# A change to a kernel

A Trainium2 kernel in raw Bass for eight cores. Each change is traced through the code before it is run; then its result is given, and at the end why.

## The inputs

The reference program's inputs, by name, type and shape, before any split over the cores:

~~~text
L0_attn_hidden_states: float32 [4, 4096, 1024]
L0_attn_norm_w: float32 [1024]
L0_attn_in_proj_w: float32 [4384, 1024]
L0_attn_conv_w: float32 [2304, 4]
L0_attn_conv_b: float32 [2304]
L0_attn_dt_bias: float32 [32]
L0_attn_A_log: float32 [32]
L0_attn_D: float32 [32]
L0_attn_ssm_norm_w: float32 [2048]
L0_attn_out_proj_w: float32 [1024, 2048]
L0_attn_post_norm_w: float32 [1024]
L0_attn_gate_w: float32 [2752, 1024]
L0_attn_up_w: float32 [2752, 1024]
L0_attn_down_w: float32 [1024, 2752]
L0_ffn_w_gate: int32 [3072, 1024]
L0_ffn_w_up: int32 [3072, 1024]
L0_ffn_w_down: int32 [1024, 3072]
~~~

## The kernel

This version passes the check below. Parts that the changes do not touch are left out, as marked.

~~~python
import contextlib
import numpy as np
import ml_dtypes
import concourse.bass as bass
import concourse.mybir as mybir
from concourse.bass_utils import run_bass_kernel_spmd
F32 = mybir.dt.float32
BF16 = mybir.dt.bfloat16
I32 = mybir.dt.int32
AF = mybir.ActivationFunctionType
ALU = mybir.AluOpType
AX = mybir.AxisListType
T = 2048
NTIL = T // 128
Q = 128
NCH = T // Q
NH, HPD, DS = 32, 64, 128
DM, DIN, CONV_DIM, DIP = 1024, 2048, 2304, 4384
NDC = DM // 128
NCC = CONV_DIM // 128
INTER1, INTER2 = 2752, 3072
DIPR = DIP + 64
EPS_LN, EPS_RMS = 1e-5, 1e-6
CW = 2052
SCL = 1.0 / 127.0
FCONST_VALS = [1e-5, 1e-6, 1.0, 0.0, -1.0, 1e-11]
OFF = {}
def _mk_off():
    o = 0
    for name, nbytes in [
            ("c_postw", 2048), ("c_ident", 256), ("c_fconst", 64), ("h_ssq", 128),
            ("c_dtb", 32), ("c_A", 32), ("c_mask", 256), ("c_identf", 512), ("c_smask", 32),
            ("c_convw", 320), ("c_convb", 96), ("c_dcol", 64), ("c_ssmcol", 64), ("nwcol", 32),
            ("pads", 128), ("mv", 256), ("bst", 128), ("av", 128), ("rO", 64), ("nA", 64),
# ... lines 35 to 41 left out
def ts(i, n=128):
    return slice(i * n, (i + 1) * n)
def build():
    nc = bass.Bass("TRN2", target_bir_lowering=False)
    es = contextlib.ExitStack()
    def din(name, shape, dtype=F32):
        return nc.dram_tensor(name, shape, dtype, kind="ExternalInput").ap()
    def dint(name, shape, dtype=F32):
        return nc.dram_tensor(name, shape, dtype, kind="Internal").ap()
# ... lines 51 to 64 left out
    out = nc.dram_tensor("out", [T, DM], F32, kind="ExternalOutput").ap()
# ... lines 66 to 72 left out
    arena = es.enter_context(nc.sbuf_tensor("ARENA", [128, OFF["END"]], mybir.dt.uint8))
    abase = nc.lookup_mloc(arena).addr
    P0 = es.enter_context(nc.psum_tensor("P0", [128, 2048], F32))
    P1 = es.enter_context(nc.psum_tensor("P1", [128, 1024], F32))
    PT = es.enter_context(nc.psum_tensor("PT", [128, 1024], BF16))
    PS = es.enter_context(nc.psum_tensor("PS", [128, 512], F32))
    def cv(name, off, shape, dtype):
        return nc.alloc_sbuf_tensor_at(name, shape, dtype, offset=abase + off)
    def sem(name):
        return es.enter_context(nc.semaphore(name))
    c_postw = cv("c_postw", OFF["c_postw"], [128, DM], BF16)
    c_dtb = cv("c_dtb", OFF["c_dtb"], [96, 1], F32)
    c_A = cv("c_A", OFF["c_A"], [96, 1], F32)
    c_mask = cv("c_mask", OFF["c_mask"], [128, 128], BF16)
    c_dcol = cv("c_dcol", OFF["c_dcol"], [128, 16], F32)
    c_ssmcol = cv("c_ssmcol", OFF["c_ssmcol"], [128, 16], F32)
    c_ident = cv("c_ident", OFF["c_ident"], [128, 128], BF16)
    c_identf = cv("c_identf", OFF["c_identf"], [128, 128], F32)
    c_smask = cv("c_smask", OFF["c_smask"], [128, 1], F32)
# ... lines 92 to 96 left out
    nwcol = cv("nwcol_s", OFF["nwcol"], [128, NDC], F32)
    consts = ((c_fconst, fconst_h), (c_ident, ident_b_h), (c_dtb, dtb_bc), (c_A, alog_bc),
              (nwcol, nwcol_h), (c_convw, conv_w), (c_convb, conv_b), (c_identf, ident_f_h),
              (c_smask, smask_h), (c_mask, mask_h), (c_dcol, dcol_h), (c_ssmcol, ssmcol_h))
    NKL = len(consts)
    k_ld, k_exp = sem("k_ld"), sem("k_exp")
    PC = (3, 7, 11, 15)
# ... lines 104 to 131 left out
    sfx = [cv(f"sfx{q}", OFF["sfx"] + q * 128, [32, 32], F32) for q in range(2)]
    ring = [P0[:, 0:1024], P0[:, 1024:2048]]
    XT = [PS[:, :].bitcast(BF16), P1[:, 0:512].bitcast(BF16)]
    PB = P1[:, 512:1024]
# ... lines 136 to 144 left out
    UN = {u: n for n, u in enumerate(order)}
# ... lines 146 to 168 left out
    with nc.Block() as block:
# ... lines 170 to 199 left out
        def _(e):
# ... lines 201 to 207 left out
            for w, n, s_ in ((Wb, 352, w_l[4]), (Wx[0], 512, w_l[0]), (Wx[1], 512, w_l[1]),
                             (Wx[2], 512, w_l[2]), (Wx[3], 512, w_l[3])):
                e.wait_ge(s_, 16)
                for dc in range(NDC):
                    mm = e.tensor_scalar(w[:, ts(dc, n)], w[:, ts(dc, n)], nwcol[:, dc:dc + 1], None,
                                         ALU.mult)
                mm.then_inc(w_sc, 1)
            def pad_out(f, n):
                e.wait_ge(b_rel, n + 1)
                e.tensor_copy(pads[:, 3 * f:3 * f + 3], raw[seq0.index(f) % 3][:, T:T + 3]
                              ).then_inc(b_pd, 1)
            for f in seq0:
# ... lines 220 to 222 left out
                if 8 <= f <= 15:
                    for m in (2 * (f - 8), 2 * (f - 8) + 1):
# ... lines 225 to 227 left out
                        e.tensor_scalar(xbf[:, :], stg[(32 + m) % 3][:, :], mv[:, 32 + 2 * m:33 + 2 * m],
                                        rO[:, m:m + 1], ALU.subtract, ALU.mult).then_inc(o_xn, 1)
            for f in range(18):
                if f == 0:
# ... lines 232 to 243 left out
            for g in range(4):
                e.wait_ge(z_l[g], 16)
                for dc in range(NDC):
                    mm = e.tensor_scalar(Wx[g][:, ts(dc, 512)], Wx[g][:, ts(dc, 512)],
                                         nwcol[:, dc:dc + 1], None, ALU.mult)
                mm.then_inc(w_sc, 1)
        @block.tensor
        def _(e):
            def u_rhs(own, tg, dc):
                return bass.AP(u_own if own else u_pre, tg * 4 * DM + dc * 128,
                               [[NTIL * DM, 128], [DM, 4], [1, 128]])
            def take(key):
                n = UN[key]
                if n >= 2:
                    e.wait_ge(b_rel, n - 1)
                if n - 2 in (UN[(0, "dt", 0, 0)], UN[(0, "dt", 0, 1)]):
                    e.wait_ge(b_dr, n - 1)
                if n - 2 in (UN[(1, "dt", 0, 0)], UN[(1, "dt", 0, 1)]):
                    e.wait_ge(b_dr, 2 + n - 1 - UN[(1, "dt", 0, 0)])
                return ring[n % 2]
# ... lines 264 to 286 left out
            def conv(f, h):
                pr = take((0, "cv", f, h))
                r = raw[seq0.index(f) % 3]
                e.wait_ge(b_rel, UN[(0, "raw", f, 1)] + 1)
                if f == PC[0]:
                    e.wait_ge(b_dg, 1)
                for q in range(2):
                    for k in range(4):
                        o = h * 1024 + q * 512 + k
                        mm = e.matmul(pr[:, ts(q, 512)], dgc[:, ts(PC.index(f) * 4 + k)],
                                      r[:, o:o + 512], start=(k == 0), stop=(k == 3))
                mm.then_inc(b_mm, 1)
            def ready(f):
                if f in PC:
                    e.wait_ge(b_rel, UN[(0, "cv", f, 1)] + 1)
                else:
                    e.wait_ge(b_si, n_sil[(0, f)])
            def xt(s, a):
                f = seq0[s]
                if a == 0:
                    ready(f)
                if s:
                    e.wait_ge(b_xw, 2 * (s - 1) + a + 1)
                for c in range(8):
                    mm = e.transpose(XT[a][:, ts(c)], sil[s % 3][:, ts(8 * a + c)], c_ident[:, :])
                mm.then_inc(b_xt, 1)
            def state(s):
                f = seq0[s]
                if s >= 2:
                    e.wait_ge(b_h, s - 1)
                else:
                    e.wait_ge(b_dv, 31)
                for c in range(NCH):
                    if c % 8 == 0:
                        e.wait_ge(b_xw, 2 * s + c // 8 + 1)
                    mm = e.matmul(PB[:, 0:128], Btp[:, ts(c)], xwp[c // 8][:, ts(c % 8)],
                                  start=(c == 0), stop=(c == NCH - 1))
                mm.then_inc(b_S, 1)
            def norm_pre(i):
                e.wait_ge(a_u, i + 1)
                if i:
                    e.wait_ge(a_ev, i)
                for dc in range(NDC):
                    mm = e.transpose(PT[:, ts(dc)], ubf[i % 2][:, ts(dc)], c_ident[:, :])
                mm.then_inc(a_tr, 1)
            def norm_own(m, which):
                if which == 0:
                    e.wait_ge(o_u, m + 1)
                    if m:
                        e.wait_ge(o_ev, m)
                else:
                    e.wait_ge(o_xn, m + 1)
                    e.wait_ge(a_ev, 17 + m)
                src = xbf if which else ubf[m % 2]
                for dc in range(NDC):
                    mm = e.transpose(PT[:, ts(dc)], src[:, ts(dc)], c_ident[:, :])
                mm.then_inc(a_tr, 1)
            e.wait_ge(k_ld, 16 * NKL)
# ... lines 345 to 408 left out
        def _(e):
            def stats(L):
                b = bst[L % 2]
                e.wait_ge(a_x[L % 3], 16 * (L // 3 + 1))
                if L >= 2:
                    e.wait_ge(a_ag, L - 1)
                for q in range(2):
                    e.bn_stats(b[:, ts(q, 6)], stg[L % 3][:, ts(q, 512)]).then_inc(a_st, 1)
                e.wait_ge(a_st, 2 * (L + 1))
                e.bn_aggr(mv[:, 2 * L:2 * L + 2], b[:, :]).then_inc(a_ag, 1)
            def norm_pre(i):
                e.wait_ge(a_ln, 2 * (i + 1))
                if i >= 2:
                    e.wait_ge(a_tr, i - 1)
                e.tensor_scalar(ubf[i % 2][:, :], stg[i % 3][:, :], mv[:, 2 * i:2 * i + 1],
                                av[:, i:i + 1], ALU.subtract, ALU.mult).then_inc(a_u, 1)
            def conv(own, f):
                n = n_cv[(own, f)]
# ... lines 427 to 436 left out
                for k in range(4):
                    wk = c_convw[:, f * 4 + k:f * 4 + k + 1]
                    for h in range(2):
                        xs = src[:, o0 + k + h * 1024:o0 + k + h * 1024 + 1024]
                        d = a[:, ts(h, 1024)]
                        if k == 0:
                            e.tensor_scalar(d, xs, wk, None, ALU.mult).then_inc(b_cv, 1)
                        else:
                            e.wait_ge(b_cv, 8 * n + 2 * (k - 1) + h + 1)
                            e.scalar_tensor_tensor(d, xs, wk, d, ALU.mult, ALU.add).then_inc(b_cv, 1)
            def dt_relu(own):
                for h in range(2):
                    n = UN[(own, "dt", 0, h)]
                    e.wait_ge(b_mm, n + 1)
                    e.wait_ge(b_rel, n + 1)
                    e.tensor_scalar(Db[0:96, ts(h, 1024)], ring[n % 2][0:96, :], c_dtb[:, 0:1], 0.0,
                                    ALU.add, ALU.max).then_inc(b_dr, 1)
            def xw_half(s, a):
# ... lines 455 to 463 left out
                e.tensor_tensor(bass.AP(xwp[a], 0, o),
                                xp.rearrange("p (c h q) -> p c h q", c=8, h=2),
                                bass.AP(dtwp, a * 8 * NH + 2 * f, [[NCH * NH, 128], [NH, 8], [1, 2], [0, 64]]),
                                ALU.mult).then_inc(b_xw, 1)
            e.wait_ge(k_ld, 16 * NKL)
            for q in range(3):
# ... lines 470 to 477 left out
            for p, f in enumerate(PC):
                mm = e.tensor_tensor(bass.AP(dgc, p * 512, [[len(PC) * 512, 128], [128, 4], [1, 128]]),
                                     bass.AP(c_ident, 0, [[128, 128], [0, 4], [1, 128]]),
                                     bass.AP(c_convw, 4 * f, [[NCC * 4, 128], [1, 4], [0, 128]]),
                                     ALU.mult)
            mm.then_inc(b_dg, 1)
            dt_relu(0)
# ... lines 485 to 491 left out
            e.wait_ge(b_dv, 1)
            e.tensor_scalar(Da[0:32, :], Db[0:32, :], c_A[0:32, 0:1], None, ALU.mult).then_inc(b_dv, 1)
            e.wait_ge(b_dv, 2)
            for c in range(NCH):
                e.tensor_tensor_scan(Da[0:32, ts(c)], Da[0:32, ts(c)], Da[0:32, ts(c)], 0.0, ALU.add,
                                     ALU.min).then_inc(b_dv, 1)
            e.wait_ge(b_dv, 18)
            e.tensor_copy(sfx[0][:, 0:16], bass.AP(Da, Q - 1, [[T, 32], [Q, NCH]])).then_inc(b_dv, 1)
# ... lines 500 to 508 left out
            e.wait_ge(b_da, 4)
            e.tensor_tensor(Da[0:32, :], Da[0:32, :], Db[0:32, :], ALU.mult).then_inc(b_dv, 1)
            for j in range(20):
                if j < 16 and j not in PC:
# ... lines 513 to 523 left out
                if j == 7:
                    e.wait_ge(o_ln, 4)
                    e.wait_ge(a_ag, 32)
                    mean = bass.AP(mv, 32, [[64, 128], [2, NTIL]])
                    e.scalar_tensor_tensor(nA[:, :], mean, -1.0, av[:, 16:32], ALU.mult,
                                           ALU.mult).then_inc(o_n, 1)
                    e.scalar_tensor_tensor(nR[:, :], mean, -1.0, rO[:, :], ALU.mult,
                                           ALU.mult).then_inc(o_n, 1)
                if j == 16:
                    dt_relu(1)
# ... lines 534 to 538 left out
            e.wait_ge(b_dv, 32)
            e.tensor_scalar(Da[0:96, :], Db[0:96, :], c_A[:, 0:1], None, ALU.mult).then_inc(b_dv, 1)
            for f in range(3, 18):
                conv(1, f)
        @block.scalar
        def _(e):
            def evac(own, f, h):
# ... lines 546 to 554 left out
                else:
# ... lines 556 to 563 left out
                    dst = raw[s % 3][:, 3 + h * 1024:3 + (h + 1) * 1024]
                e.activation(dst, ring[n % 2], AF.Copy).then_inc(b_rel, 1)
            def silu(own, f):
                n = n_cv[(own, f)]
                e.wait_ge(b_cv, 8 * (n + 1))
                if own:
                    dst = xbc[:, f * CW + 3:f * CW + 3 + T]
                else:
                    s = seq0.index(f)
                    if s >= 3:
                        e.wait_ge(b_xt, 2 * (s - 2))
                    dst = sil[s % 3][:, :]
                e.activation(dst, acc[n % 2][:, :], AF.Silu, bias=c_convb[:, f:f + 1]).then_inc(b_si, 1)
            def silu_pe(f, h):
                n, s = UN[(0, "cv", f, h)], seq0.index(f)
                e.wait_ge(b_mm, n + 1)
                if h == 0:
                    e.wait_ge(b_xt, 2 * (s - 2))
                e.activation(sil[s % 3][:, ts(h, 1024)], ring[n % 2], AF.Silu,
                             bias=c_convb[:, f:f + 1]).then_inc(b_rel, 1)
            def dt_abs(own):
                for h in range(2):
                    n = UN[(own, "dt", 0, h)]
                    e.wait_ge(b_mm, n + 1)
                    e.activation(Da[0:96, ts(h, 1024)], ring[n % 2][0:96, :], AF.Abs,
                                 bias=c_dtb[:, 0:1]).then_inc(b_rel, 1)
            def dt_log(own):
                k = 4 * own
                e.wait_ge(b_rel, UN[(own, "dt", 0, 1)] + 1)
                e.activation(Da[0:96, :], Da[0:96, :], AF.Exp, scale=-1.0).then_inc(b_da, 1)
                e.wait_ge(b_da, k + 1)
                e.activation(Da[0:96, :], Da[0:96, :], AF.Ln, bias=1.0).then_inc(b_da, 2)
            def norm_scale(ln_out, var, n_ln, bias, scale, s_):
                e.activation(ln_out, var, AF.Ln, bias=bias, scale=scale).then_inc(s_, 1)
                e.wait_ge(s_, n_ln)
                e.activation(ln_out, ln_out, AF.Exp, scale=-0.5).then_inc(s_, 1)
# ... lines 600 to 603 left out
            e.wait_ge(k_exp, 1)
            e.activation(c_A[:, :], c_A[:, :], AF.Copy, scale=-1.0).then_inc(k_exp, 1)
            for i in range(NTIL + 1):
                if i < NTIL:
# ... lines 608 to 610 left out
                if i:
                    e.wait_ge(a_tr, i)
                    e.activation(u_pre[:, ts(i - 1, DM)], PT[:, :], AF.Copy).then_inc(a_ev, 1)
            def norm_out(m):
                e.wait_ge(a_tr, 16 + 2 * m + 1)
                e.activation(u_own[:, ts(m, DM)], PT[:, :], AF.Copy).then_inc(a_ev, 1)
            def norm_out_ffn(m):
                e.wait_ge(a_tr, 16 + 2 * m + 2)
                if m >= 2:
                    e.wait_ge(o_st[m % 2], 16 * (m // 2))
                e.activation(xnT[m % 2][:, :], PT[:, :], AF.Copy).then_inc(o_ev, 1)
            def norm_in(m):
                e.wait_ge(a_x[(32 + m) % 3], 16 * ((32 + m) // 3 + 1))
                e.wait_ge(a_tr, 16 + max(0, 2 * (m - 2) + 1))
                e.activation(ubf[m % 2][:, :], stg[(32 + m) % 3][:, :], AF.Identity,
                             bias=nA[:, m:m + 1], scale=av[:, 16 + m:17 + m]).then_inc(o_u, 1)
# ... lines 627 to 630 left out
            e.wait_ge(b_ct, 1)
            e.activation(pads[:, 51:54], PB[:, 125:128], AF.Copy).then_inc(b_cp, 1)
            evac(0, 0, 0)
            evac(0, 0, 1)
# ... lines 635 to 640 left out
            for j in range(2, 20):
# ... lines 642 to 657 left out
                if j >= 4:
                    e.wait_ge(b_S, j - 3)
                    e.activation(Hst[:, ts(j - 4)], PB[:, 0:128], AF.Copy,
                                 scale=c_smask[:, 0:1]).then_inc(b_h, 1)
                if 9 <= j <= 16:
                    norm_out_ffn(m + 1)
                if j == 7:
                    e.wait_ge(a_ag, 32)
                    var = bass.AP(mv, 33, [[64, 128], [2, NTIL]])
                    norm_scale(av[:, 16:32], var, 1, 1e-11, 1.0 + EPS_RMS, o_ln)
                    norm_scale(rO[:, :], var, 3, EPS_LN, 1.0, o_ln)
                    e.wait_ge(o_n, 2)
                if 8 <= j <= 15:
                    norm_in(2 * (j - 8))
                    norm_in(2 * (j - 8) + 1)
                if j == 16:
                    dt_abs(1)
                if j > 16:
                    evac(1, j - 17, 0)
                    evac(1, j - 17, 1)
            dt_log(1)
            for f in range(3, 18):
                evac(1, f, 0)
                evac(1, f, 1)
                silu(1, f - 3)
            for v in range(2 * NTIL):
                g, i = divmod(v, NTIL)
                n = UN[(1, "z", i, g)]
                e.wait_ge(b_mm, n + 1)
                if v >= 4:
                    e.wait_ge(b_zo[v % 4], 16 * (v // 4))
                e.activation(zst[v % 4][:, :], ring[n % 2], AF.Silu).then_inc(b_rel, 1)
                if v in (1, 3, 5):
                    silu(1, 15 + v // 2)
    def phase_scan():
        so = OFF["R_S"] + 8192
        x_tok = [cv(f"s_x{p}", so + p * 4096, [128, DIN], BF16) for p in range(2)]
        xw = cv("s_xw", so + 8192, [128, DIN], BF16)
        E = [cv(f"s_E{q}", so + 12288 + q * 2048 if q < 3 else OFF["lamT"], [128, 1024], BF16)
             for q in range(4)]
        Rl = [cv(f"s_R{p}", so + 18432 + p * 8192, [128, NH * Q], BF16) for p in range(2)]
        Ll = cv("s_L", so + 34816, [128, T], BF16)
        pd = cv("s_pd", so + 38912, [128, NCH * 64], F32)
        H_bf = cv("s_Hb", so + 43008, [128, DIN], BF16)
        G = cv("s_G", so + 47104, [128, NCH * Q], BF16)
        B_tok = cv("s_B", so + 51200, [128, NCH * DS], BF16)
        xn_t = [cv(f"s_xn{p}", so + 55296 + p * 4096, [128, DM], F32) for p in range(2)]
        diagD = cv("s_dD", so + 63488, [128, DIN], BF16)
        y3 = cv("s_y3", so + 67584, [128, DIN], BF16)
        ynT = cv("s_ynT", so + 71680, [128, DIN], BF16)
        sz = [cv(f"s_sz{p}", so + 75776 + p * 4096, [128, DIN], BF16) for p in range(2)]
        assert so + 83968 <= OFF["R_B"]
        wout = cv("wout", OFF["R_B"], [128, 16 * DM], BF16)
        wst = xn_t
        zp = cv("s_zp", OFF["R_E"] + 16 * CW * 2, [128, DIN], BF16)
        gam = cv("s_gam", OFF["c_postw"], [128, NCH * NH], F32)
        ssq = cv("s_ssq", OFF["devscr"], [128, 2], F32)
        gs = cv("s_gs", OFF["s_gs"], [32, NCH], F32)
        La = cv("s_La", so + 55296, [128, T], F32)
        T3 = cv("s_T3", so + 67584, [128, T], BF16)
        rm = cv("s_rm", so + 43008, [128, T], BF16)
        pair = [P0[:, 0:1024], P0[:, 1024:2048]]
        p_st, p_rm, p_v = sem("p_st"), sem("p_rm"), sem("p_v")
        p_a, p_w, p_wt, p_g, p_gv = sem("p_a"), sem("p_w"), sem("p_wt"), sem("p_g"), sem("p_gv")
        p_b, p_bv, p_L, p_gd = sem("p_b"), sem("p_bv"), sem("p_L"), sem("p_gd")
        p_sel, p_dD, s_wl, s_wo = sem("p_sel"), sem("p_dD"), [sem("s_wl0"), sem("s_wl1")], sem("s_wo")
        s_xq = sem("s_xq")
        s_xt, s_el, s_z, s_y = sem("s_xt"), sem("s_el"), sem("s_z"), sem("s_y")
        s_s, s_yt, s_oh, s_o = sem("s_s"), sem("s_yt"), sem("s_oh"), sem("s_o")
        s_zp, s_g, s_eg, s_hh = sem("s_zp"), sem("s_g"), sem("s_eg"), sem("s_hh")
        s_ye, s_tail = sem("s_ye"), sem("s_tail")
        s_ex, s_sq, s_hb, s_rs, s_xe = sem("s_ex"), sem("s_sq"), sem("s_hb"), sem("s_rs"), sem("s_xe")
        s_xw, s_hg = sem("s_xw"), sem("s_hg")
        s_sz, s_xn = [sem("s_sz0"), sem("s_sz1")], [sem("s_xn0"), sem("s_xn1")]
        s_rl, s_st = [sem("s_rl0"), sem("s_rl1")], [sem("s_st0"), sem("s_st1")]
        def xb(f, c):
            o = f * CW + 3 + c * Q
            return xbc[:, o:o + Q]
        def per_head(buf, o):
            return bass.AP(buf, o, [[buf.shape[1], 128], [1, 16], [0, HPD]])
        with nc.Block() as block:
            @block.sync
            def _(e):
                for p in range(2):
                    e.dma_start(Rl[p][0:96, :], sel_h).then_inc(p_sel, 16)
                for c in range(2):
                    e.dma_start(sz[c][:, :], sz_dram[ts(c), :]).then_inc(s_sz[c], 16)
                e.wait_ge(p_a, 2)
                e.dma_start(bass.AP(gam_dram.tensor, 0, [[1, NH], [NH, NCH]]),
                            gs[:, :], allow_slow_non_contiguous=True).then_inc(p_gd, 16)
                e.wait_ge(p_v, 12)
                for g in range(3):
                    e.dma_start(bass.AP(lam_dram.tensor, g * NCH * NH * Q,
                                        [[Q, NH], [NH * Q, NCH], [1, Q]]),
                                bass.AP(T3, 32 * g * T, [[T, 32], [Q, NCH], [1, Q]])
                                ).then_inc(p_st, 16)
                e.wait_ge(p_gd, 16)
                e.dma_start(gam[:, :], bass.AP(gam_dram.tensor, 0, [[0, 128], [1, NCH * NH]])
                            ).then_inc(p_gd, 16)
                e.wait_ge(p_st, 48)
                def lam_rows(c):
                    e.dma_start(Rl[c % 2][96:99, :],
                                bass.AP(lam_dram.tensor, c * NH * Q,
                                        [[NCH * NH * Q, 3], [1, NH * Q]])).then_inc(s_rl[c % 2], 16)
                for c in range(2):
                    lam_rows(c)
                for f in range(16):
                    if f >= 2:
                        e.wait_ge(s_wo, f - 1)
                    e.dma_start(wst[f % 2][:, :], w_out[ts(f), :]).then_inc(s_wl[f % 2], 16)
                e.wait_ge(s_wo, 16)
                for c in range(2):
                    e.dma_start(xn_t[c][:, :], x_own[ts(c), :]).then_inc(s_xn[c], 16)
                for c in range(NCH + 1):
                    if c + 2 < NCH:
                        e.wait_ge(s_el, 8 * (c + 1))
                        lam_rows(c + 2)
                        e.wait_ge(s_g, 2 * c + 2)
                        e.dma_start(sz[c % 2][:, :], sz_dram[ts(c + 2), :]).then_inc(s_sz[c % 2], 16)
                    if c >= 1:
                        q = (c - 1) % 2
                        e.wait_ge(s_tail, c)
                        e.dma_start(h1_dram[ts(c - 1), :], xn_t[q][:, :]).then_inc(s_st[q], 16)
                        if c + 1 < NCH:
                            e.wait_ge(s_st[q], 16 * ((c - 1) // 2 + 1))
                            e.dma_start(xn_t[q][:, :], x_own[ts(c + 1), :]).then_inc(s_xn[q], 16)
                for q in range(2):
                    e.wait_ge(s_st[q], 16 * (NCH // 2))
            @block.tensor
            def _(e):
                for c in range(NCH):
                    mm = e.matmul(P0[:, ts(c)], xb(16, c), xb(17, c), start=True, stop=True)
                mm.then_inc(p_g, 1)
                for q in range(2):
                    if q:
                        e.wait_ge(p_bv, 1)
                    for j in range(8):
                        mm = e.transpose(PT[:, ts(j)], xb(16, 8 * q + j), c_ident[:, :])
                    mm.then_inc(p_b, 1)
                e.wait_ge(p_w, 1)
                for c in range(NCH):
                    mm = e.transpose(P1[:, ts(c, 64)], Da[0:64, ts(c)], c_identf[0:64, 0:64])
                mm.then_inc(p_wt, 1)
                def el(c, j):
                    if j == 0:
                        e.wait_ge(s_rl[c % 2], 16 * (c // 2 + 1))
                        if c == 0:
                            e.wait_ge(p_L, 6)
                            e.wait_ge(p_sel, 32)
                    if c or j:
                        e.wait_ge(s_ex, 8 * c + j)
                    e.matmul(PS[:, :], c_ident[:, :],
                             bass.AP(c_mask, 0, [[128, 128], [0, 4], [1, 128]]),
                             start=True, stop=False)
                    e.matmul(PS[:, :], Ll[0:99, ts(c)], Rl[c % 2][0:99, ts(j, 512)],
                             start=False, stop=True).then_inc(s_el, 1)
                def xt(c, a):
                    if a == 1:
                        e.wait_ge(s_xe, 2 * c + 1)
                    elif c == 0:
                        e.wait_ge(p_bv, 2)
                    elif c == 1:
                        e.wait_ge(s_xe, 2)
                    else:
                        e.wait_ge(s_ye, 2 * (c - 1))
                    for j in range(8):
                        mm = e.transpose(PT[:, ts(j)], xb(8 * a + j, c), c_ident[:, :])
                    mm.then_inc(s_xt, 1)
                def yt(c, a):
                    e.wait_ge(s_g, 2 * c + a + 1)
                    if a == 1:
                        e.wait_ge(s_ye, 2 * c + 1)
                    elif c + 1 < NCH:
                        e.wait_ge(s_xe, 2 * c + 4)
                    else:
                        e.wait_ge(s_ye, 2 * c)
                    for j in range(8):
                        mm = e.transpose(PT[:, ts(j)], y3[:, ts(8 * a + j)], c_ident[:, :])
                    mm.then_inc(s_yt, 1)
                def zz(c, a):
                    e.wait_ge(s_hb, 2 * c + a + 1)
                    if c == 0 and a == 0:
                        e.wait_ge(p_gv, 1)
                    for q in range(2):
                        mm = e.matmul(pair[a][:, ts(q, 512)], xb(17, c),
                                      H_bf[:, (2 * a + q) * 512:(2 * a + q + 1) * 512],
                                      start=True, stop=True)
                    mm.then_inc(s_z, 1)
                def yy(c, a):
                    e.wait_ge(s_zp, 2 * c + a + 1)
                    if c == 0 and a == 0:
                        e.wait_ge(p_dD, 1)
                    for j in range(8):
                        e.matmul(pair[a][:, ts(j)], xb(8 * a + j, c), diagD[:, ts(8 * a + j)],
                                 start=(j % 4 == 0), stop=False)
                    e.wait_ge(s_xe, 2 * c + a + 1)
                    e.wait_ge(s_eg, 8 * c + 4 * (a + 1))
                    for j in range(16):
                        h = 16 * a + j
                        e.matmul(pair[a][:, ts(j, 64)], E[h // 8][:, ts(h % 8)],
                                 x_tok[c % 2][:, ts(h, 64)], start=False, stop=False)
                    for q in range(2):
                        mm = e.matmul(pair[a][:, ts(q, 512)], c_ident[:, :],
                                      zp[:, (2 * a + q) * 512:(2 * a + q + 1) * 512],
                                      start=False, stop=True)
                    mm.then_inc(s_y, 1)
                def ss(c, a):
                    e.wait_ge(s_g, 2 * c + a + 1)
                    e.wait_ge(s_xw, 2 * c + a + 1)
                    for q in range(2):
                        mm = e.matmul(pair[a][:, ts(q, 512)], B_tok[:, ts(c)],
                                      xw[:, (2 * a + q) * 512:(2 * a + q + 1) * 512],
                                      start=True, stop=True)
                    mm.then_inc(s_s, 1)
                def oo(c, f0, f1):
                    if f0 == 0 and c:
                        e.wait_ge(s_tail, c)
# ... lines 875 to 914 left out
                        yt(c, 0)
                    if po:
                        oo(c - 1, 8, 10)
                    if nxt:
                        el(c + 1, 3)
                    if live:
                        ss(c, 1)
                    if po:
                        oo(c - 1, 10, 12)
                    if nxt:
                        el(c + 1, 4)
                    if po:
                        oo(c - 1, 12, 14)
                    if nxt:
                        el(c + 1, 5)
                    if po:
                        oo(c - 1, 14, 16)
                    if live:
                        yt(c, 1)
                    if nxt:
                        el(c + 1, 6)
                        el(c + 1, 7)
            @block.vector
            def _(e):
                e.memset(rm[0:96, :], 1.0).then_inc(p_rm, 1)
                e.memset(Ll[0:99, :], 1.0).then_inc(p_rm, 1)
                e.wait_ge(p_rm, 2)
                e.memset(bass.AP(rm, 0, [[T, 96], [Q, NCH], [1, 1]]), 0.0).then_inc(p_rm, 1)
                e.wait_ge(p_rm, 3)
                e.tensor_tensor_scan(La[0:96, :], rm[0:96, :], Da[0:96, :], 0.0, ALU.mult,
                                     ALU.add).then_inc(p_v, 1)
                e.tensor_scalar_max(Db[0:96, :], Db[0:96, :], 1e-30).then_inc(p_v, 1)
                e.wait_ge(p_v, 1)
                e.tensor_copy(Da[0:32, :], La[0:32, :]).then_inc(p_v, 1)
                e.wait_ge(p_a, 1)
                e.tensor_tensor(Db[0:96, :], Db[0:96, :], La[0:96, :],
                                ALU.subtract).then_inc(p_v, 1)
                e.wait_ge(p_v, 4)
                e.tensor_tensor(Da[32:64, :], Db[32:64, :],
                                bass.AP(La, 32 * T + Q - 1, [[T, 32], [Q, NCH], [0, Q]]),
                                ALU.add).then_inc(p_v, 1)
                e.tensor_copy(T3[0:96, :], La[0:96, :]).then_inc(p_v, 1)
                e.wait_ge(p_v, 6)
                e.wait_ge(p_a, 2)
                e.tensor_tensor(La[0:96, :], La[0:96, :], T3[0:96, :],
                                ALU.subtract).then_inc(p_v, 1)
                e.wait_ge(p_v, 7)
                e.tensor_copy(T3[32:64, :], La[32:64, :]).then_inc(p_v, 1)
                e.tensor_copy(T3[64:96, :], La[64:96, :]).then_inc(p_v, 1)
                e.wait_ge(p_v, 9)
                e.tensor_tensor(La[64:96, :], La[64:96, :], T3[64:96, :],
                                ALU.subtract).then_inc(p_v, 1)
                e.wait_ge(p_v, 10)
                e.tensor_copy(T3[64:96, :], La[64:96, :]).then_inc(p_v, 2)
                for q in range(2):
                    e.wait_ge(p_b, q + 1)
                    e.tensor_copy(B_tok[:, ts(q, 1024)], PT[:, :]).then_inc(p_bv, 1)
                e.tensor_tensor(bass.AP(diagD, 0, [[DIN, 128], [128, 16], [1, 128]]),
                                bass.AP(c_ident, 0, [[128, 128], [0, 16], [1, 128]]),
                                bass.AP(c_dcol, 0, [[16, 128], [1, 16], [0, 128]]),
                                ALU.mult).then_inc(p_dD, 1)
                e.wait_ge(p_wt, 1)
                e.tensor_copy(pd[:, :], P1[:, :]).then_inc(p_wt, 1)
                for c in range(-1, NCH + 1):
                    live, nxt, po = 0 <= c < NCH, c + 1 < NCH, c >= 1
                    def z_scale(a):
                        e.wait_ge(s_z, 2 * c + a + 1)
                        if c == 0:
                            e.wait_ge(p_wt, 2)
                        e.tensor_tensor(zp[:, ts(a, 1024)], pair[a],
                                        per_head(pd, c * 64 + 16 * a), ALU.mult).then_inc(s_zp, 1)
                    def gate(a):
                        e.wait_ge(s_y, 2 * c + a + 1)
                        if a == 0:
                            e.wait_ge(s_sz[c % 2], 16 * (c // 2 + 1))
                            if c:
                                e.wait_ge(s_sq, c)
                        e.tensor_tensor(y3[:, ts(a, 1024)], pair[a], sz[c % 2][:, ts(a, 1024)],
                                        ALU.mult).then_inc(s_g, 1)
                    def score(j):
                        b = E[j // 2]
                        o = (j % 2) * 512
                        e.wait_ge(s_ex, 8 * (c + 1) + j + 1)
                        if c == -1 and j == 0:
                            e.wait_ge(p_gv, 1)
                        e.tensor_tensor(bass.AP(b, o, [[1024, 128], [128, 4], [1, 128]]),
                                        bass.AP(b, o, [[1024, 128], [128, 4], [1, 128]]),
                                        bass.AP(G, (c + 1) * Q, [[NCH * Q, 128], [0, 4], [1, 128]]),
                                        ALU.mult).then_inc(s_eg, 1)
                    def h_add(a):
                        e.wait_ge(s_s, 2 * c + a + 1)
                        e.wait_ge(s_hg, 2 * c + a + 1)
                        e.tensor_tensor(Hst[:, ts(a, 1024)], Hst[:, ts(a, 1024)], pair[a],
                                        ALU.add).then_inc(s_hh, 1)
                    def yt_out(a):
                        e.wait_ge(s_yt, 2 * c + a + 1)
                        if c and a == 0:
                            e.wait_ge(s_oh, c)
                        if c and a == 1:
                            e.wait_ge(s_o, c)
                        e.tensor_copy(ynT[:, ts(a, 1024)], PT[:, :]).then_inc(s_ye, 1)
                    def tail():
                        q = (c - 1) % 2
                        e.wait_ge(s_o, c)
                        e.wait_ge(s_rs, 2 * c)
                        e.wait_ge(s_xq, c)
                        e.scalar_tensor_tensor(xn_t[q][:, :], P1[:, :], ssq[:, q:q + 1],
                                               xn_t[q][:, :], ALU.mult, ALU.add).then_inc(s_tail, 1)
                    if live:
                        z_scale(0)
                        z_scale(1)
                        gate(0)
                    if nxt:
                        score(0)
                    if live:
                        gate(1)
                    if nxt:
                        score(1)
                    if live:
                        h_add(0)
                    if nxt:
                        score(2)
                    if live:
                        yt_out(0)
                    if nxt:
                        score(3)
                    if live:
                        h_add(1)
                    if nxt:
                        score(4)
                        score(5)
                    if po:
                        tail()
                    if live:
                        yt_out(1)
                    if nxt:
                        score(6)
                        score(7)
            @block.gpsimd
            def _(e):
                e.wait_ge(p_v, 4)
                e.tensor_copy(Ll[0:96, :], Db[0:96, :]).then_inc(p_L, 1)
                e.wait_ge(p_v, 5)
                e.wait_ge(p_L, 1)
                e.tensor_tensor(Db[0:96, :], Db[0:96, :], Ll[0:96, :], ALU.subtract).then_inc(p_L, 1)
                e.wait_ge(p_L, 2)
                e.tensor_copy(Ll[32:64, :], Db[32:64, :]).then_inc(p_L, 1)
                e.wait_ge(p_L, 3)
                e.tensor_copy(Ll[64:96, :], Db[64:96, :]).then_inc(p_L, 1)
                e.wait_ge(p_L, 4)
                e.tensor_tensor(Db[64:96, :], Db[64:96, :], Ll[64:96, :],
                                ALU.subtract).then_inc(p_L, 1)
                e.wait_ge(p_L, 5)
                e.tensor_copy(Ll[64:96, :], Db[64:96, :]).then_inc(p_L, 1)
                e.wait_ge(p_L, 6)
                e.wait_ge(p_gd, 32)
                e.wait_ge(p_wt, 2)
                for c in range(-1, NCH):
                    if c >= 0:
                        for a in range(2):
                            e.wait_ge(s_hb, 2 * c + a + 1)
                            e.tensor_tensor(Hst[:, ts(a, 1024)], Hst[:, ts(a, 1024)],
                                            per_head(gam, c * NH + 16 * a), ALU.mult).then_inc(s_hg, 1)
                    if c + 1 < NCH:
                        for a in range(2):
                            e.wait_ge(s_xe, 2 * (c + 1) + a + 1)
                            if c >= 0:
                                e.wait_ge(s_s, 2 * c + a + 1)
                            e.tensor_tensor(xw[:, ts(a, 1024)], x_tok[(c + 1) % 2][:, ts(a, 1024)],
                                            per_head(pd, (c + 1) * 64 + 32 + 16 * a),
                                            ALU.mult).then_inc(s_xw, 1)
            @block.scalar
            def _(e):
                e.wait_ge(p_v, 2)
                e.activation(Db[0:96, :], Db[0:96, :], AF.Ln).then_inc(p_a, 1)
                e.activation(gs[:, :], bass.AP(La, Q - 1, [[T, 32], [Q, NCH]]),
                             AF.Exp).then_inc(p_a, 1)
                e.wait_ge(p_v, 5)
                e.activation(Da[0:64, :], Da[0:64, :], AF.Exp).then_inc(p_w, 1)
                e.wait_ge(p_g, 1)
                e.activation(G[:, :], P0[:, :], AF.Copy).then_inc(p_gv, 1)
                for a in range(2):
                    e.activation(H_bf[:, ts(a, 1024)], Hst[:, ts(a, 1024)], AF.Copy).then_inc(s_hb, 1)
                def x_norm(c):
                    q = c % 2
                    e.wait_ge(s_xn[q], 16 * (c // 2 + 1))
                    e.activation(xn_t[q][:, :], xn_t[q][:, :], AF.Identity, bias=nR[:, c:c + 1],
                                 scale=rO[:, c:c + 1]).then_inc(s_xq, 1)
                for c in range(-1, NCH + 1):
                    live, nxt = 0 <= c < NCH, c + 1 < NCH
                    def ex(j):
                        if nxt:
                            e.wait_ge(s_el, 8 * (c + 1) + j + 1)
                            if live:
                                e.wait_ge(s_y, 2 * c + 1 + j // 4)
                            e.activation(E[j // 2][:, ts(j % 2, 512)], PS[:, :],
                                         AF.Exp).then_inc(s_ex, 1)
                        if c < 1:
                            f = 8 * (c + 1) + j
                            e.wait_ge(s_wl[f % 2], 16 * (f // 2 + 1))
                            e.activation(wout[:, ts(f, DM)], wst[f % 2][:, :], AF.Copy,
                                         scale=c_ssmcol[:, f:f + 1]).then_inc(s_wo, 1)
                        if j == 3 and c >= 1:
                            x_norm(c - 1)
                    def h_cast(a):
                        if live and nxt:
                            e.wait_ge(s_hh, 2 * c + a + 1)
                            e.activation(H_bf[:, ts(a, 1024)], Hst[:, ts(a, 1024)],
                                         AF.Copy).then_inc(s_hb, 1)
                    def x_out(a):
                        if nxt:
                            e.wait_ge(s_xt, 2 * (c + 1) + a + 1)
                            if c == -1:
                                e.wait_ge(p_wt, 1)
                            e.activation(x_tok[(c + 1) % 2][:, ts(a, 1024)], PT[:, :],
                                         AF.Copy).then_inc(s_xe, 1)
                    x_out(0)
                    ex(0)
                    x_out(1)
                    ex(1)
                    ex(2)
                    if live:
                        q = c % 2
                        e.wait_ge(s_g, 2 * c + 2)
                        e.wait_ge(s_xw, 2 * c + 2)
                        if c >= 2:
                            e.wait_ge(s_tail, c - 1)
                        e.activation(x_tok[q][:, :], y3[:, :], AF.Square,
                                     accum_out=ssq[:, q:q + 1]).then_inc(s_sq, 1)
                    ex(3)
                    h_cast(0)
                    ex(4)
                    h_cast(1)
                    ex(5)
                    ex(6)
                    if live:
                        e.wait_ge(s_sq, c + 1)
                        e.activation(ssq[:, q:q + 1], ssq[:, q:q + 1], AF.Ln, bias=EPS_RMS,
                                     scale=1.0 / DIN).then_inc(s_rs, 1)
                        e.wait_ge(s_rs, 2 * c + 1)
                        e.activation(ssq[:, q:q + 1], ssq[:, q:q + 1], AF.Exp,
                                     scale=-0.5).then_inc(s_rs, 1)
# ... lines 1157 to 1163 left out
    WR = [cv(f"F_w{p}", fo + 131072 + p * 16384, [128, 8192], BF16) for p in range(2)]
    WD = cv("F_wd", fo + 163840, [128, 16 * DM], BF16)
    IO = [cv(f"F_io{p}", fo + 196608 + p * 4096, [128, DM], F32) for p in range(2)]
# ... lines 1167 to 1171 left out
    hssq = cv("F_ssq", OFF["h_ssq"], [128, 4], F32)
    pairs = [P0[:, 0:1024], P0[:, 1024:2048], P1[:, 0:1024]]
    PX = PS[:, 0:512].bitcast(BF16)
    NU2, NU1 = NK2 * NG, NK1 * NG
    NGR = 6
    U0 = (0, NU2 + NTIL)
    def kw1(k):
        return min(128, INTER1 - k * 128)
    def slot_of(n, g):
        return (n * 7 + g) % 2
# ... lines 1182 to 1192 left out
    with nc.Block() as block:
        @block.gpsimd
        def _(e):
            def group(n, g, s_, cnt, wgh, wuh, inter):
                c0 = g * 512
                cn = min(512, inter - c0)
                for w, src in ((0, wgh), (4096, wuh)):
                    e.dma_start(bass.AP(WR[s_], w, [[8192, 128], [512, NDC], [1, cn]]),
                                bass.AP(src.tensor, c0, [[inter, 128], [128 * inter, NDC],
                                                         [1, cn]])).then_inc(f_ws[s_], 16)
# ... lines 1203 to 1302 left out
        def _(e):
            def norm_tile(i):
                p = i % 2
                e.wait_ge(h_hn, i + 1)
                if i:
                    e.wait_ge(h_ev, i)
                for dc in range(NDC):
                    mm = e.transpose(PX[:, ts(dc)], hnb[p][:, ts(dc)], c_ident[:, :])
                mm.then_inc(h_tr, 1)
            for n in range(2):
# ... lines 1313 to 1390 left out
        def _(e):
            def norm_scale(i):
                p = i % 2
                if i == 0:
                    e.wait_ge(h_pw, 16)
                if i % 4 == 0:
                    e.wait_ge(h_r, 2 * (i // 4 + 1))
                if i >= 2:
                    e.wait_ge(h_tr, i - 1)
                e.scalar_tensor_tensor(hnb[p][:, :], h1g[:, ts(i % 4, DM)],
                                       hssq[:, i % 4:i % 4 + 1], c_postw[:, :],
                                       ALU.mult, ALU.mult).then_inc(h_hn, 1)
            def norm_out(i):
                p = i % 2
                e.wait_ge(h_tr, i + 1)
                if i >= 2:
                    e.wait_ge(h_to[p], 16 * (i // 2))
                e.tensor_copy(hnT[p][:, :], PX).then_inc(h_ev, 1)
            for n in range(2):
                nk = (NK2, NK1)[n]
                for v in range(nk * NG):
# ... lines 1412 to 1423 left out
                    e.tensor_tensor(Hh[0:kw, o:o + 512], Hh[0:kw, o:o + 512],
                                    pairs[u % 3][0:kw, 512:1024], ALU.mult).then_inc(f_rel, 1)
                for i in range(NTIL):
                    p = i % 2
# ... lines 1428 to 1430 left out
                    e.scalar_tensor_tensor(IO[p][:, :], pairs[u % 3],
                                           SCL * SCL if n == 0 else 1.0, IO[p][:, :], ALU.mult,
                                           ALU.add).then_inc(f_rel, 1)
    es.close()
    return nc
def prep_inputs(full, core):
# ... lines 1437 to 1441 left out
    m = {
# ... lines 1443 to 1461 left out
        "sel": np.tile(np.repeat(np.eye(NH, dtype=np.float32), Q, axis=1),
                       (3, 1)).astype(ml_dtypes.bfloat16),
        "mask": np.where(np.triu(np.ones((128, 128))) > 0, 0.0, -1e30).astype(ml_dtypes.bfloat16),
        "post_w_bc": np.broadcast_to(np.asarray(full["L0_attn_post_norm_w"])[None, :],
                                     (128, DM)).copy(),
        "dtb_bc": np.ascontiguousarray(np.tile(np.asarray(full["L0_attn_dt_bias"], np.float32)[:, None], (3, 1))),
        "alog_bc": np.ascontiguousarray(np.tile(np.asarray(full["L0_attn_A_log"], np.float32)[:, None], (3, 1))),
        "ident_b": np.eye(128, dtype=np.float32).astype(ml_dtypes.bfloat16),
        "ident_f": np.eye(128, dtype=np.float32),
        "fconst": np.broadcast_to(np.asarray(FCONST_VALS, np.float32)[None, :],
                                  (128, len(FCONST_VALS))).copy(),
        "smask": np.full((128, 1), 1.0 if h == 1 else 0.0, np.float32),
# ... lines 1474 to 1477 left out
def kernel(**inputs):
    nc = build()
    in_maps = [prep_inputs(inputs, c) for c in range(8)]
    res = run_bass_kernel_spmd(nc, in_maps, core_ids=list(range(8)))
    y = np.empty((4, 4096, DM), np.float32)
    for c in range(8):
        b_, h_ = c // 2, c % 2
        y[b_, h_ * T:(h_ + 1) * T, :] = np.asarray(res.results[c]["out"])
    return y
~~~

## The check

Each version is built for the chip and then run in the instruction-level simulator with its race detector on. The run must end, and the outputs must be finite and agree with the reference within bounds. A version can fail by a data race, a semaphore race, a deadlock, NaN or inf, wrong values, a read of memory that it has not written, or a refusal by the build. The simulator fills memory that was never written with NaN and refuses most reads of bytes that still belong to an earlier tile.

## Change 1, to the kernel above

~~~diff
--- before.py
+++ after.py
@@ -719,6 +719,7 @@
         pair = [P0[:, 0:1024], P0[:, 1024:2048]]
         p_st, p_rm, p_v = sem("p_st"), sem("p_rm"), sem("p_v")
         p_a, p_w, p_wt, p_g, p_gv = sem("p_a"), sem("p_w"), sem("p_wt"), sem("p_g"), sem("p_gv")
+        p_gm = sem("p_gm")
         p_b, p_bv, p_L, p_gd = sem("p_b"), sem("p_bv"), sem("p_L"), sem("p_gd")
         p_sel, p_dD, s_wl, s_wo = sem("p_sel"), sem("p_dD"), [sem("s_wl0"), sem("s_wl1")], sem("s_wo")
         s_xq = sem("s_xq")
@@ -806,11 +807,8 @@
                             e.wait_ge(p_sel, 32)
                     if c or j:
                         e.wait_ge(s_ex, 8 * c + j)
-                    e.matmul(PS[:, :], c_ident[:, :],
-                             bass.AP(c_mask, 0, [[128, 128], [0, 4], [1, 128]]),
-                             start=True, stop=False)
                     e.matmul(PS[:, :], Ll[0:99, ts(c)], Rl[c % 2][0:99, ts(j, 512)],
-                             start=False, stop=True).then_inc(s_el, 1)
+                             start=True, stop=True).then_inc(s_el, 1)
                 def xt(c, a):
                     if a == 1:
                         e.wait_ge(s_xe, 2 * c + 1)
@@ -973,6 +971,13 @@
                                 bass.AP(c_ident, 0, [[128, 128], [0, 16], [1, 128]]),
                                 bass.AP(c_dcol, 0, [[16, 128], [1, 16], [0, 128]]),
                                 ALU.mult).then_inc(p_dD, 1)
+                e.tensor_scalar(c_mask[:, :], c_mask[:, :], 0.0, None, ALU.is_equal).then_inc(p_gm, 1)
+                e.wait_ge(p_gm, 1)
+                e.wait_ge(p_g, 1)
+                e.tensor_tensor(bass.AP(G, 0, [[NCH * Q, 128], [Q, NCH], [1, Q]]),
+                                P0[:, :].rearrange("p (c q) -> p c q", c=NCH),
+                                bass.AP(c_mask, 0, [[128, 128], [0, NCH], [1, Q]]),
+                                ALU.mult).then_inc(p_gv, 1)
                 e.wait_ge(p_wt, 1)
                 e.tensor_copy(pd[:, :], P1[:, :]).then_inc(p_wt, 1)
                 for c in range(-1, NCH + 1):
@@ -997,10 +1002,11 @@
                         e.wait_ge(s_ex, 8 * (c + 1) + j + 1)
                         if c == -1 and j == 0:
                             e.wait_ge(p_gv, 1)
-                        e.tensor_tensor(bass.AP(b, o, [[1024, 128], [128, 4], [1, 128]]),
-                                        bass.AP(b, o, [[1024, 128], [128, 4], [1, 128]]),
-                                        bass.AP(G, (c + 1) * Q, [[NCH * Q, 128], [0, 4], [1, 128]]),
-                                        ALU.mult).then_inc(s_eg, 1)
+                        e.scalar_tensor_tensor(
+                            bass.AP(b, o, [[1024, 128], [128, 4], [1, 128]]),
+                            bass.AP(b, o, [[1024, 128], [128, 4], [1, 128]]), 3e38,
+                            bass.AP(G, (c + 1) * Q, [[NCH * Q, 128], [0, 4], [1, 128]]),
+                            ALU.min, ALU.mult).then_inc(s_eg, 1)
                     def h_add(a):
                         e.wait_ge(s_s, 2 * c + a + 1)
                         e.wait_ge(s_hg, 2 * c + a + 1)
@@ -1091,8 +1097,6 @@
                              AF.Exp).then_inc(p_a, 1)
                 e.wait_ge(p_v, 5)
                 e.activation(Da[0:64, :], Da[0:64, :], AF.Exp).then_inc(p_w, 1)
-                e.wait_ge(p_g, 1)
-                e.activation(G[:, :], P0[:, :], AF.Copy).then_inc(p_gv, 1)
                 for a in range(2):
                     e.activation(H_bf[:, ts(a, 1024)], Hst[:, ts(a, 1024)], AF.Copy).then_inc(s_hb, 1)
                 def x_norm(c):
~~~

### Trace

1. The diff, hunk by hunk.
 - A new semaphore `p_gm` in `phase_scan`.
 - Tensor queue, `el`: the identity matmul that adds `c_mask` into PS is removed. The remaining matmul becomes `start=True, stop=True`. It touches PS (one bank) and `s_el`.
 - Vector prologue: `c_mask` is rewritten in place by `ALU.is_equal` with 0.0, and `p_gm` goes to 1. G is then written from P0 times `c_mask`, after `p_g`, and increments `p_gv`.
 - Vector `score`: `tensor_tensor` becomes `scalar_tensor_tensor` with min 3e38, then mult by G, in place on E.
 - Scalar prologue: `e.wait_ge(p_g, 1)` and the G copy with its `p_gv` increment are removed.

2. `p_gm` has one increment and one wait, both on the vector queue, with target 1. The semaphores printed for the scan phase come to 47 before the change. The total for the kernel cannot be formed from the printed lines, but one more against the 256 on the core, of which some are reserved, is small growth. This closes.

3. PS accumulation in `el`. Before, the mask matmul had `start=True` and the second matmul added to it. Now `e.matmul(PS[:, :], Ll[0:99, ts(c)], Rl[c % 2][0:99, ts(j, 512)], start=True, stop=True)` is the only writer.
 - The output is 128 partitions by 512 fp32, exactly one bank. It clears the bits and overwrites, which is the single-matmul form of the Trainium skill's page on PSUM.
 - The first trip (c=0, j=0) still waits for `s_rl[0]` 16, `p_L` 6 and `p_sel` 32. A middle trip (c=5, j=3) waits for `s_ex` 43. The last (c=15, j=7) waits for `s_ex` 127.
 - `s_el` rises by one per call, as before, to 128. Did the removed matmul carry a wait or an increment? It carried neither. The counts stand.

4. Does the mask have the same orientation when moved onto G? In PS the partition is the `Ll` column s, and the free index is (head, q). The old mask matmul with an identity put `c_mask[s, q]` on every head.
 - G comes from `e.matmul(P0[:, ts(c)], xb(16, c), xb(17, c), ...)`, so its partition is the column s of tile 16 and its free index is q of tile 17.
 - The new product broadcasts `c_mask` by `[[128, 128], [0, NCH], [1, Q]]`, giving G[s, c, q] times mask[s, q]. Head broadcasting stays in `score` through `[0, 4]`.
 - The host mask is `np.where(np.triu(...) > 0, 0.0, -1e30)` in bf16. Zero maps to 1.0 and -1e30 maps to 0.0. The diagonal is inside `triu` and is kept. The orientation agrees.

5. The in-place rewrite of `c_mask`. Who else reads those bytes? Its load is among `consts`, and the vector queue waits `k_ld` for `16 * NKL` in the earlier block. The only printed compute reader was the mask matmul in `el`, now gone. The write happens once per run, since the prologue is not in a loop. `gam` sits on `OFF["c_postw"]` with 512 fp32 = 2048 bytes, exactly the size given to `c_postw`, so it does not run on into `c_mask`. The vector reader then waits `p_gm` 1, which the Trainium skill's VectorE page requires for a read after a write on one engine. No second reader is printed.

6. The G write. P0 is read over 2048 fp32, four banks, by one vector instruction with one PSUM input and one SBUF input; the skill's PSUM page allows one tensor input from PSUM. The output is bf16 in SBUF.
 - The wait `p_g` 1 sits on the last of 16 matmuls, and matmuls finish in order, so all of P0 is written.
 - Next writer of P0: `zz(0, 0)` waits `p_gv` 1 on the tensor queue, and every later P0 use follows on that queue. The transposes running meanwhile go to PT and P1, which are other banks. No bank is shared.
 - G occupies so+47104 to so+51200. Its neighbours are `H_bf`/`rm`, ending at 47104, and `B_tok`, starting at 51200. La starts at 55296. No overlap arises.

7. Does moving G off the scalar queue remove an order that later scalar writes needed?
 - The next scalar instructions write `H_bf`, which lies on `rm`. `rm` is last read by the scan, whose completion is `p_v` 1; the scalar queue has already waited `p_v` 5.
 - `x_out(0)` waits `s_xt` 1, behind `p_bv` 2 on the tensor queue. The first E write waits `s_el` 1, from a matmul later than the `p_g` matmuls in the same queue. The `wout` copies come after that.
 - So any protection that `p_g` gave is regained through tensor order before E or `wout` is written. `H_bf` is the only write that moves ahead, and it touches no operand of those matmuls.

8. Can the new vector wait deadlock? The tensor queue issues the 16 G matmuls first and needs nothing from this block for them. The vector queue reaches `p_g` only after both `p_bv` increments and `diagD`, all of which it can finish. `p_wt` depends on `p_w`, from the scalar queue after `p_v` 5, which the vector issued earlier. PE lines 875 to 914 are partly hidden, but `zz`'s `p_gv` wait depends on nothing later than this prologue. No cycle.

9. `p_gv` has one increment, from the vector queue. Its waits are `zz(0, 0)` and `score(0)` at c=-1, both for 1. The second is the vector waiting on its own completed write of G, so all later scores are covered as well. No other increment can meet them.

10. Values: with no mask before `AF.Exp`, does the upper exponent overflow? The exponent is La[q] - La[s] + log dt[s]. For s > q the difference of decreasing sums is positive, and over 128 steps may exceed about 88. E in bf16 could then hold +inf.
 - `score` applies min with 3e38 first, which is finite in fp32, then multiplies by G = 0 there, giving 0. The multiply order matters: the operand order (out, in0, scalar, in1, op0, op1) matches `scalar_tensor_tensor(d, xs, wk, d, ALU.mult, ALU.add)` in `conv`.
 - Kept entries have exponents bounded by log dt plus a nonpositive sum, well below 3e38, so min leaves them alone.
 - Could NaN arise instead? The PS sum is of finite bf16 pieces with 0/1 selectors, so no inf minus inf occurs, and exp of +large is +inf by the skill's ScalarE page. Min removes it before the zero.

11. Does anything read E between `ex` and `score`? `yy` waits `s_eg` at `8 * c + 4 * (a + 1)`: 4 for c=0, a=0, so E[0] and E[1] are scored first; at c=15, a=1 it is 128. `ex` rewrites E only after `s_y`. An inf in E is thus seen only by `score`. One residual doubt remains: whether the simulator objects to an intermediate +inf in E. The printed check asks that outputs be finite, while its failure list names inf without saying where it is looked for.

12. Operand legality: `score` uses three-dimensional patterns as before, on SBUF, all from partition 0, so no two inputs start in different quadrants. The immediate is a float. The in-place form is unchanged. `P0[:, :].rearrange` splits one dimension of 2048 into 16 by 128 contiguously.

13. Weighing: orders, counts and the mask algebra all hold. The riskiest new access is the unmasked exponential feeding `score`, closed by `ALU.min` with 3e38 ahead of `ALU.mult` with the zeroed G. The next riskiest is the vector read of P0, closed by `p_g` before and `p_gv` in `zz` after. The forecast is a pass, with a remaining chance that an overflow to inf in E is itself flagged.

Verdict before the run: it passes the check (chance of passing: 80 in 100).

### Result

The version produced NaN or inf.

~~~text
NonfiniteError: dt.float32@PS_set:[[512, 128], [1, 512]]_acted has 7982 nonfinite elements, 12.1795654296875%
~~~

## Trying a fix

Step 10 foresaw +inf in E and step 11 left open whether it is flagged. The message answers: the result of `AF.Exp` on PS is itself checked, 7982 of 128 x 512 elements, so `ALU.min` with 3e38 comes too late. The exponent needs its ceiling before `AF.Exp`.

~~~diff
--- before.py
+++ after.py
@@ -720,5 +720,6 @@
         p_st, p_rm, p_v = sem("p_st"), sem("p_rm"), sem("p_v")
         p_a, p_w, p_wt, p_g, p_gv = sem("p_a"), sem("p_w"), sem("p_wt"), sem("p_g"), sem("p_gv")
-        p_gm = sem("p_gm")
+        p_gm, p_cp, s_cl = sem("p_gm"), sem("p_cp"), sem("s_cl")
+        cap = cv("s_cap", OFF["c_smask"], [128, 2], F32)
         p_b, p_bv, p_L, p_gd = sem("p_b"), sem("p_bv"), sem("p_L"), sem("p_gd")
         p_sel, p_dD, s_wl, s_wo = sem("p_sel"), sem("p_dD"), [sem("s_wl0"), sem("s_wl1")], sem("s_wo")
@@ -935,4 +936,5 @@
             @block.vector
             def _(e):
+                e.memset(cap[:, 1:2], 64.0).then_inc(p_cp, 1)
                 e.memset(rm[0:96, :], 1.0).then_inc(p_rm, 1)
                 e.memset(Ll[0:99, :], 1.0).then_inc(p_rm, 1)
@@ -1098,4 +1100,5 @@
                 e.wait_ge(p_v, 5)
                 e.activation(Da[0:64, :], Da[0:64, :], AF.Exp).then_inc(p_w, 1)
+                e.wait_ge(p_cp, 1)
                 for a in range(2):
                     e.activation(H_bf[:, ts(a, 1024)], Hst[:, ts(a, 1024)], AF.Copy).then_inc(s_hb, 1)
@@ -1110,8 +1113,11 @@
                         if nxt:
                             e.wait_ge(s_el, 8 * (c + 1) + j + 1)
+                            e.activation(PS[:, :], PS[:, :], AF.Relu, bias=cap[:, 1:2],
+                                         scale=-1.0).then_inc(s_cl, 1)
+                            e.wait_ge(s_cl, 8 * (c + 1) + j + 1)
                             if live:
                                 e.wait_ge(s_y, 2 * c + 1 + j // 4)
                             e.activation(E[j // 2][:, ts(j % 2, 512)], PS[:, :],
-                                         AF.Exp).then_inc(s_ex, 1)
+                                         AF.Exp, bias=cap[:, 1:2], scale=-1.0).then_inc(s_ex, 1)
                         if c < 1:
                             f = 8 * (c + 1) + j
~~~

`AF.Relu` leaves max(64 - x, 0) in PS, and `AF.Exp` then gives exp(min(x, 64)), finite in fp32 and bf16; the zeroed G removes the capped entries. Both run on the scalar queue, ordered by `s_cl`, which reaches 128; the next matmul still waits for `s_ex`. The constant takes four unused bytes of the 32 given to `c_smask`. Remaining risks are two more semaphores, fp32 rounding near 64 and a second fault hidden behind the first. A pass is likely. Chance of passing: 85 in 100.

The patched version passed the check.

The run confirms that a ceiling before `AF.Exp` ends the non-finite result and that the new counts and constant work in the simulator; the patched version was not run on a chip. It removes the overflow that the check reports and keeps the mask on G. It adds one `ACTIVATE` for each 128 x 512 result in PS. The min with 3e38 in `score` is now redundant and could go. That the `c_smask` bytes are unused also rests on left-out lines.

## Why change 1 failed

The deciding rule comes from the message: the value it names is PS after the activation (`_acted`), so the activation's result itself is tested, whatever a later instruction makes of it. Before the change the mask matmul protected these lines: it put -1e30 into PS where s > q, so those entries became exp(-1e30) = 0.

On a chip (not run), any overflow value other than NaN becomes at most 3e38 and meets G = 0, giving 0. By the code's arithmetic only the checker objects.

The trace in hindsight. Step 11 stopped too early. Its sentence "An inf in E is thus seen only by `score`" holds for the kernel's own instructions, but the check also tests the activation's result, and step 11 left that as "One residual doubt". Its remark that the failure list names inf "without saying where it is looked for" is true of the printed check; the message settles the point. Step 10 had already derived that the exponent may pass about 88, so the open point carried the whole forecast and deserved more weight. Step 10 also asked whether `ALU.min` rescues the final value, which is not all that the check tests.

Step 10's citation was too strong: the Trainium skill's ScalarE page gives +Inf to +Inf for an infinite input, while the input here is finite and large. Step 13 went wrong: it called the unmasked exponential closed by `ALU.min`, which comes after the value that the check tests, and so forecast a pass. The patched version sets the ceiling ahead of the exponential instead.

The recounts in steps 2, 3 and 6 (47 semaphores, 43 and 127, the G range) hold.

To carry over. When a mask moves from before an exponential to after it, work out the largest unmasked exponent and treat an overflow at the activation as a failure if the check covers values on the way, whatever a later min or zero does to it.
